# A change to a kernel

A Trainium2 kernel in raw Bass. Each change is traced through the code before it is run; then its result is given, and at the end why.

## The inputs

The reference program's inputs, by name, type and shape:

~~~text
x: float32 [32, 128, 128]
cond_64: float32 [32, 64]
mask_BxS_bf1: bool [32, 128]
L0_cond_wt: float32 [8, 128]
L0_cond_wg: float32 [8, 64]
L0_cond_w_gate: float32 [8, 128, 64]
L0_cond_w_up: float32 [8, 128, 64]
L0_cond_w_down: float32 [8, 64, 128]
L0_cond_sw_gate: float32 [128, 128]
L0_cond_sw_up: float32 [128, 128]
L0_cond_sw_down: float32 [128, 128]
L0_attn_W_qkv: float32 [128, 384]
L0_attn_b_qkv: float32 [384]
L0_attn_ln_w: float32 [128]
L0_attn_ln_b: float32 [128]
L0_cond2_g_norm: float32 [128]
L0_cond2_Wq: float32 [128, 1024]
L0_cond2_Wkv: float32 [128, 128]
L0_cond2_q_scale: float32 [64]
L0_cond2_k_scale: float32 [64]
L0_cond2_null_attn_bias: float32 [16]
L0_cond2_w0: float32 [1, 128]
L0_cond2_b0: float32 [128]
L0_cond2_g0: float32 [128]
L0_cond2_w1: float32 [128, 128]
L0_cond2_b1: float32 [128]
L0_cond2_g1: float32 [128]
L0_cond2_w2: float32 [128, 16]
L0_cond2_b2: float32 [16]
L0_cond2_Wout: float32 [1024, 128]
L0_cond2_g_out: float32 [128]
L0_ffn_w1_w: float32 [512, 128]
L0_ffn_w1_s: float32 [512]
L0_ffn_w2_w: float32 [512, 128]
L0_ffn_w2_s: float32 [512]
L0_ffn_h1_w: float32 [512, 512]
L0_ffn_h1_s: float32 [512]
L0_ffn_h2_w: float32 [512, 512]
L0_ffn_h2_s: float32 [512]
L0_ffn_w3_w: float32 [128, 512]
L0_ffn_w3_s: float32 [128]
~~~

## The kernel

This version passes the check below. Parts that the changes do not touch are left out, as marked.

~~~python
import concourse.bass as bass
from concourse import mybir
from contextlib import ExitStack
B, S, D = 32, 128, 128
GB = 4
NG = B // GB
GT = GB * S
E, EM = 8, 64
NC_ = E * EM // 128
NX = NC_ + 1
HEADS, DH = 16, 64
NP = HEADS // 2
NK = S + 1
HID = 512
NO = HID // 128
# ... lines 16 to 19 left out
ORDER = {
    "pe": """
        rw.0 sim.0 exp.0 sim.1 exp.1-2 sim.2 exp.3 sim.3 exp.4 down.0 PT.0 sim.4 zT.0 PT.1 sim.5 qkv.0 l1.0 PT.2
        sim.6 l1.1 PV.0 l1.2-3 l2.0 sim.7 PT.3 scores.0 l2.1 PT.4 sim.8 z.0 PT.5 l2.2 sim.9 l2.3 mix.0 PV.1 PT.6
        sim.10 l3.0 PT.7 sim.11 z.1 PV.2 sim.12 PV.3 PT.8 l3.1 z.2 PT.9 sim.13 l3.2-3 z.3 xnT.0 PT.10 sim.14
        PV.4 q.0-1 sim.15 PT.11 kv.0 qs.0 l4.0 qs.1 q.2-3 PT.12 q.4 qs.2 PV.5 qs.3 q.5 z.4 qs.4 q.6 qs.5 q.7
        qs.6 PT.13 qs.7 PT.14 z.5 PT.15 kT.0 PV.6-7 z.6-7
    """,
    "act": """
        xh.0 rw.0 exp.0-4 ex.0-2 PT.0 down.0 zT.0 ex.3 PT.1 qkv.0 l1.0-1 PT.2 l1.2-3 ex.4-5 PT.3 PV.0 l2.0-1
        PT.4 ex.6 PT.5 ex.7 l2.2 PV.1 PT.6 l2.3 ex.8 PT.7 ex.9 PV.2 ex.10 l3.0 PV.3 PT.8 l3.1 ex.11 PT.9 l3.2-3
# ... lines 31 to 37 stand in the diff
        max.12 xnT.0 inv.11 PT.10 sim.14 max.13 q.0 sim.15 inv.12 max.14 q.1 kv.0 inv.13 max.15 PT.11 l4.0
        inv.14 maskn.0 q.2-3 PT.12 inv.15 kT.0 q.4-7 ssq.0 PT.13-15 vs.0
    """,
    "pool": """
        zT.0 pn.0 bias.4 pn.1 bias.5 pn.2 bias.6 pn.3 bias.7-10 pn.4 bias.11 pn.5-7 bias.12 ln1.0 bias.13 xb.0
        pn.8-9 bias.14 ln2.0 pn.10-11 bias.15 pn.12-14 bias+.0 kv.0 pn.15 bias+.1-3 qn.0-3
    """,
    "sp": """
        rw.0 l4.0 maskn.0
    """,
}
def parsed(text):
    items = []
    for item in text.split():
        step, ks = item.split(".")
        first, *last = ks.split("-")
        items += [(step, k) for k in range(int(first), int(last[0] if last else first) + 1)]
# ... lines 55 to 61 stand in the diff
SHIFT = {"A": 1, "B": 0, "C": -1}
USES = {"rw": "M", "exp": "MMM", "down": "M", "qkv": "MMM", "scores": "M", "mix": "M", "xnT": "M",
        "kv": "M", "q": "M", "ssq": "", "kT": "M", "sim": "SS", "PT": "T", "PV": "T", "zT": "M",
        "l1": "MM", "l2": "M", "l3": "M", "l4": "M"}
BANKS = {"M": 3, "S": 2, "T": 2}
def uses(step, k):
    if step == "qs":
        return "S" if k == 0 else ""
    return "MM" if (step, k) == ("exp", NX - 1) else USES.get(step, "")
def stages_of(it):
    return [s for s in "ABC" if 0 <= it + SHIFT[s] < NG]
def bank_plan():
    last, plan = {}, {}
    for it in range(-1, NG + 1):
        active, turn, here = stages_of(it), {r: 0 for r in BANKS}, {}
        for step, k in ORDER["pe"]:
            for n, ring in enumerate(uses(step, k)):
                bank = (ring, turn[ring] % BANKS[ring])
# ... lines 80 to 82 left out
                here[step, k, n] = (bank, last.get(bank), it)
                last[bank] = (step, k, n, it)
        plan[it] = {u: (bank, before and (*before[:3], it - before[3])) for u, (bank, before, _) in here.items()}
    for it in range(LOOP, NG - 1):
# ... lines 87 to 89 left out
def layer_kernel(nc, a, out):
# ... lines 91 to 93 left out
    with ctx:
        def sb(name, shape, dt=fp32):
            return ctx.enter_context(nc.sbuf_tensor("sb_" + name, shape, dt))
        def sem(name):
            return ctx.enter_context(nc.semaphore("s_" + name))
        class Signal:
            def __init__(self, name, per_group):
                self.sem, self.per = sem(name), per_group
            def at(self, g, n):
                v = g * self.per + n
                return max(v, 0) if isinstance(v, int) else v
        xg, xh, xl = sb("xg", [128, GT]), sb("xh", [128, GT], f32r), sb("xl", [128, GT], f32r)
        xs = sb("xs", [128, GB, D])
# ... lines 107 to 113 left out
        wt, wgT, condT = sb("wt", [128, E]), sb("wgT", [64, E]), sb("condT", [64, B])
        pw1, pw2, pb2 = sb("pw1", [128, 128]), sb("pw2", [128, HEADS]), sb("pb2", [HEADS, 1])
        NCOL = 4 * NO + 8
        cols = sb("cols", [128, NCOL])
        w1s, w2s, h1s, h2s = (cols[:, NO * i:NO * i + NO] for i in range(4))
        bq, bk, gnorm, gout, qsc, ksc, nkey, nval = (cols[:, 4 * NO + i:4 * NO + i + 1] for i in range(8))
        NROW = 9 * 128 + 2 * DH + HEADS
        rows = sb("rows", [128, NROW])
        lnw, lnb, bv, w3s, pw0, pb0, pg0, pb1, pg1 = (rows[:, 128 * i:128 * i + 128] for i in range(9))
        nkey_r, nval_r = rows[:, 1152:1152 + DH], rows[:, 1152 + DH:1152 + 2 * DH]
        nbias = rows[:, 1152 + 2 * DH:NROW]
        mask = sb("mask", [128, GB, S], u8)
        ident = sb("ident", [128, 128])
# ... lines 127 to 138 stand in the diff
        gs = sb("gs", [128, 2, GT])
        hT = sb("hT", [128, NX, GT])
        yT, xnT = ([sb(name + n, [128, GT], f32r) for n in "hl"] for name in ("yT", "xnT"))
        qT, kT = hT[:, 0], hT[:, 1]
        v1, st = (gs[:, n].rearrange("p (b d) -> p b d", b=GB) for n in range(2))
        sq = hT[:, 0:2]
        ksq = hT[:, 2, 0:GB * DH].rearrange("p (b d) -> p b d", b=GB)
        kd = hT[:, 2].rearrange("p (b n d) -> p b n d", b=GB, n=2)
        kv, n1 = (hT[:, n].rearrange("p (b d) -> p b d", b=GB) for n in (3, 4))
        bs = sb("bs", [128, 3, GB, 6])
# ... lines 149 to 152 left out
        qs = sb("qs", [128, NP, GT])
        vz = sb("vz", [128, GB, 2, 3 * DH], f32r)
        ss, rk = sb("ss", [128, GB]), sb("rk", [128, GB])
        qss, rq = sb("qss", [128, GB * HEADS]), sb("rq", [128, GB * HEADS])
        kbd = sb("kbd", [128, GB, 2, NK])
        sm = sb("sm", [128, HEADS, NK])
        nmx, den, rden = sb("nmx", [128, HEADS]), sb("den", [128, HEADS]), sb("rden", [128, HEADS])
        pTh, pTl, oT = sb("pTh", [128, HEADS, S], f32r), sb("pTl", [128, HEADS, S], f32r), sb("oT", [128, NP, S])
        n3, zT = sb("n3", [128, GB, D]), [sb("zT" + n, [128, GT], f32r) for n in "hl"]
        al, hA, hB = sb("al", [128, 2, GT]), sb("hA", [128, NO, GT]), sb("hB", [128, NO, GT])
# ... lines 163 to 168 stand in the diff
        prev = hB[0:HEADS, 2, 0:2 * S]
        cg = hB[0:64, 3, 0:B * E]
        r1 = [hB[:, 1, 64 + B * i:64 + B * (i + 1)] for i in range(6)]
        turned_bias = sm[:, :, 0:S]
        wgu_raw = hT[:].rearrange("p c t -> p (c t)")[:, 0:2 * NX * 128].rearrange("p (n m) -> p n m", n=2)
# ... lines 174 to 180 stand in the diff
        pst = sb("pst", [128, 6])
        pmv = sb("pmv", [128, 2])
        prs = sb("prs", [128, 2])
        nkr = sb("nkr", [128, 3])
        banks = {(r, i): ctx.enter_context(nc.psum_tensor(f"ps_{r}{i}", [128, 512], fp32))
                 for r, n in BANKS.items() for i in range(n)}
        zbank = ctx.enter_context(nc.psum_tensor("ps_z", [128, 512], fp32))
        toeplitz = nc.dram_tensor("toeplitz", (HEADS, 2 * S), fp32, kind="Internal").ap()
        load = {n: sem("ld_" + n) for n in a if n not in ("x", "mask")}
        mask_loaded = Signal("mask_loaded", 16)
        s_toep, s_toepl = sem("toep_stored"), sem("bias_loaded")
        const = sem("const")
        pa, pd, pp, pg = sem("pro_act"), sem("pro_dve"), sem("pro_pe"), sem("pro_pool")
        x_loaded, xs_loaded = Signal("x_loaded", 16), Signal("xs_loaded", 16)
        xb_ready = Signal("xb_ready", 1)
        x1_in_b, x1_in_c = Signal("x1_in_b", 1), Signal("x1_in_c", 1)
        own_x = Signal("own_x", 4)
# ... lines 198 to 204 stand in the diff
        hidden = Signal("hidden", NX)
        parts_high, parts_low = {n: sem("high_" + n) for n in parts}, {n: sem("low_" + n) for n in parts}
        y_low, xn_low, z_low = Signal("y_low", 1), Signal("xn_low", 1), Signal("z_low", 1)
        y_psum, y_copied = Signal("y_psum", 1), Signal("y_copied", 1)
        qkv_psum, qk_copied, v_ready = Signal("qkv_psum", 3), Signal("qk_copied", 2), Signal("v_ready", 1)
        scores_psum, banded = Signal("scores_psum", 1), Signal("banded", 1)
        mix_psum = Signal("mix_psum", 1)
        mixed = Signal("mixed", 1)
        n2_ready, xn_psum, xn_copied = Signal("n2_ready", 1), Signal("xn_psum", 1), Signal("xn_copied", 1)
# ... lines 214 to 227 left out
        pv_psum, ot_copied = Signal("pv_psum", GB * 2), Signal("ot_copied", GB * 2)
        z_psum, n3_ready = Signal("z_psum", GB * 2), Signal("n3_ready", 1)
        zT_psum, zT_copied = Signal("zT_psum", 1), Signal("zT_copied", 1)
        l1_psum, silued, l1_ready = Signal("l1_psum", 2 * NO), Signal("silued", NO), Signal("l1_ready", NO)
        l2_psum, l2_ready = Signal("l2_psum", NO), Signal("l2_ready", NO)
        l3_psum, l3_ready = Signal("l3_psum", NO), Signal("l3_ready", NO)
        l4_psum, scaled, out_ready = Signal("l4_psum", 1), Signal("scaled", 1), Signal("out_ready", 1)
        stored = sem("stored")
        DRAINED = {}
# ... lines 237 to 243 stand in the diff
        DRAINED |= {("q", c, 0): (q_copied, c + 1) for c in range(NP)}
        DRAINED |= {("sim", p // 2, p % 2): (biased, p + 1) for p in range(GB * NP)}
        DRAINED |= {("PT", n, 0): (pt_low, n + 1) for n in range(4 * GB)}
        DRAINED |= {("PV", n, 0): (ot_copied, n + 1) for n in range(2 * GB)}
        for o in range(NO):
            DRAINED |= {("l1", o, 0): (silued, o + 1), ("l1", o, 1): (l1_ready, o + 1),
                        ("l2", o, 0): (l2_ready, o + 1), ("l3", o, 0): (l3_ready, o + 1)}
        def kind(it):
            return it if isinstance(it, int) else LOOP
        def bank(it, step, k, n=0):
            return banks[PLAN[kind(it)][step, k, n][0]]
        def drained_before(it, step, k, n=0):
# ... lines 256 to 258 left out
            signal, count = DRAINED[before[:3]]
# ... lines 260 to 273 left out
        def _(sp):
# ... lines 275 to 277 left out
            fetch("rows", rows[:], bass.AP(tensor=a["rows"].tensor, offset=0, ap=[[0, 128], [1, NROW]]))
# ... lines 279 to 292 left out
            sp.dma_start(turned_bias, bass.AP(tensor=toeplitz.tensor, offset=0,
                                        ap=[[1, 128], [2 * S, HEADS], [1, S]])).then_inc(s_toepl, 16)
# ... lines 295 to 301 left out
            def load_x(it, g, k):
                sp.wait_ge(x_low.sem, x_low.at(g, 0))
                sp.dma_start(xg[:], a["xT"][:, bass.ds(g * GT, GT)]).then_inc(x_loaded.sem, 16)
                sp.wait_ge(own_x.sem, own_x.at(g, 0))
                sp.dma_start(xs[:], a["x"][bass.ds(g * GB, GB), :, :].rearrange("b p f -> p b f"))\
                    .then_inc(xs_loaded.sem, 16)
            def load_mask(it, g, k):
                first = g * GT if isinstance(g, int) else sp.snap(g * GT)
                sp.wait_ge(mask_row.sem, mask_row.at(g, 0))
                sp.dma_start(mask[:].rearrange("p b s -> p (b s)"),
                             a["mask"][bass.ds(first, GT)].unsqueeze(0).broadcast_to([128, GT]))\
                    .then_inc(mask_loaded.sem, 16)
            def store(it, g, k):
                sp.wait_ge(out_ready.sem, out_ready.at(g, 1))
                sp.dma_start(out[bass.ds(g * GB, GB), :, :].rearrange("b p f -> p b f"), res[:]).then_inc(stored, 16)
            iterations(sp, ORDER["sp"], {"rw": load_x, "maskn": load_mask, "l4": store})
            sp.wait_ge(stored, 16 * NG)
        @block.gpsimd
        def _(pool):
            pool.memset(ident[:], 0.0)
            pool.memset(band[:], 1.0 / 64.0)
            pool.memset(sel_raw, 0.0)
            pool.memset(ones[:], 1.0)
            pool.memset(eps[:], LN_EPS)
            pool.memset(mhalf[:], -0.5)
            pool.memset(kbd[:], 0.0)
            pool.memset(prev, -BIG)
            pool.memset(flip, 0.0)
            pool.iota(pi[:], [[0, 1]], base=S - 1, channel_multiplier=-1).then_inc(const, 1)
            pool.wait_ge(const, 1)
            pool.affine_select(ident[:], ident[:], [[-1, 128]], ALU.not_equal, 1.0, base=0, channel_multiplier=1)
# ... lines 333 to 340 stand in the diff
            pool.wait_ge(const, 2)
            pool.affine_select(band[:], band[:], [[-1, 128]], ALU.is_ge, 0.0, base=SPAN - 1, channel_multiplier=1)\
                .then_inc(const, 1)
            def power(out_, var, base, add, gate):
                pool.wait_ge(pd, gate)
                pool.tensor_scalar(prs[:, 0:1], var, add, 1.0, ALU.add, ALU.mult).then_inc(pg, 1)
                pool.wait_ge(pg, base)
                pool.tensor_tensor(out_, prs[:, 0:1], mhalf[:, 0:1], ALU.pow).then_inc(pg, 1)
            power(prs[:, 1:2], pmv[:, 1:2], 1, LN_EPS, 4)
            power(prs[:, 1:2], pmv[:, 1:2], 3, LN_EPS, 9)
            pool.wait_ge(pd, 15)
            pool.tensor_tensor(nkr[:, 2:3], nkr[:, 1:2], mhalf[:, 0:1], ALU.pow).then_inc(pg, 1)
            pool.wait_ge(load["rows"], 16)
            pool.tensor_copy(biasm[:, :, 0], nbias).then_inc(pg, 1)
# ... lines 355 to 364 left out
            ln1, ln2, ln3 = (rsqrt(w, s, n) for w, s, n in ((0, "x", 1), (1, "x", 2), (2, "z", 1)))
            def add_lnb(it, g, k):
                pool.wait_ge(xs_loaded.sem, xs_loaded.at(g, 16))
                pool.tensor_tensor(xs[:], xs[:], lnb.unsqueeze(1).broadcast_to([128, GB, D]), ALU.add)\
# ... lines 369 to 376 left out
            def bias(it, g, j):
# ... lines 378 to 380 left out
                pool.tensor_tensor(biasm[:, heads, 1:NK], bias0[:, heads],
                                   maskn[:, j // 4].unsqueeze(1).broadcast_to([128, 4, S]), ALU.add)\
                    .then_inc(bias_ready.sem, 1)
            def p_norm(it, g, j):
                heads = slice(j % 4 * 4, j % 4 * 4 + 4)
                pool.wait_ge(rden_ready.sem, rden_ready.at(g, j + 1))
                pool.tensor_tensor(sm[:, heads, 1:NK], sm[:, heads, 1:NK],
                                   rden[:, heads].unsqueeze(2).broadcast_to([128, 4, S]), ALU.mult)\
                    .then_inc(p_normed.sem, 1)
            iterations(pool, ORDER["pool"], {"xb": add_lnb, "ln1": ln1, "ln2": ln2, "kv": k_norm, "qn": q_norm,
                                             "pn": p_norm, "bias": bias,
                                             "bias+": bias, "zT": ln3})
        @block.scalar
        def _(act):
            for n in range(2):
# ... lines 396 to 398 left out
                act.activation(ph[2], banks["S", 0][:, 0:128], ACT.Copy).then_inc(pa, 1)
            act.wait_ge(pp, 4)
            act.wait_ge(load["pb2"], 16)
            act.activation(prev[:, 0:S], banks["S", 1][0:HEADS, 0:S], ACT.Identity, bias=pb2[:]).then_inc(pa, 1)
            act.wait_ge(load["wg"], 16)
            act.wait_ge(load["wu"], 16)
            act.activation(wgu[0][:], wgu_raw, ACT.Copy).then_inc(w_high, 1)
            act.wait_ge(pd, 19)
            act.activation(rt[1], rt[0], ACT.Exp).then_inc(pa, 1)
            for n in range(4):
                act.wait_ge(pp, 6 + n)
                act.activation(bias0[:, 4 * n:4 * n + 4].rearrange("p h s -> p (h s)"),
                               banks["ST"[n // 2], n % 2][:], ACT.Copy).then_inc(pa, 1)
            def weights_high(*names):
                for n in names:
                    act.wait_ge(load[n], 16)
                    act.activation(parts[n][0][:], raw[n], ACT.Copy).then_inc(parts_high[n], 1)
            def expert(it, g, c):
                if kind(it) == -1 and c == NX - 1:
                    weights_high("wqkv", "wkv2", "wq2", "w12")
                act.wait_ge(expert_psum.sem, expert_psum.at(g, 3 * c + 1))
                act.wait_ge(mix_psum.sem, mix_psum.at(g, 0))
                act.wait_ge(hidden.sem, hidden.at(g, max(c - 1, 0)))
                act.activation(gs[:, c % 2], bank(it, "exp", c, 0)[:], ACT.Copy).then_inc(gate_copied.sem, 1)
            def x_split(it, g, k):
                act.wait_ge(x_loaded.sem, x_loaded.at(g, 16))
                act.wait_ge(expert_psum.sem, expert_psum.at(g, 0))
                act.activation(xh[:], xg[:], ACT.Copy).then_inc(x_high.sem, 1)
# ... lines 427 to 433 stand in the diff
                act.activation(yT[0][:], bank(it, "down", 0)[:], ACT.Copy).then_inc(y_copied.sem, 1)
            def qk(it, g, k):
                for n, (dst, b) in enumerate(((qT, bq), (kT, bk))):
                    act.wait_ge(qkv_psum.sem, qkv_psum.at(g, n + 1))
                    act.wait_ge(scores_psum.sem, scores_psum.at(g, 0))
                    act.activation(dst, bank(it, "qkv", 0, n)[:], ACT.Identity, bias=b).then_inc(qk_copied.sem, 1)
            def xn(it, g, k):
                act.wait_ge(xn_psum.sem, xn_psum.at(g, 1))
                act.wait_ge(kv_psum.sem, kv_psum.at(g, 0))
                act.wait_ge(q_psum.sem, q_psum.at(g, 0))
                act.activation(xnT[0][:], bank(it, "xnT", 0)[:], ACT.Copy, scale=gnorm).then_inc(xn_copied.sem, 1)
            def q_tile(it, g, c):
                act.wait_ge(q_psum.sem, q_psum.at(g, c + 1))
                act.wait_ge(ssq_psum.sem, ssq_psum.at(g, max(c - 1, 0)))
                act.activation(sq[:, c % 2], bank(it, "q", c)[:], ACT.Square).then_inc(q_squared.sem, 1)
            def kT_copy(it, g, k):
                act.wait_ge(kT_psum.sem, kT_psum.at(g, 1))
                act.wait_ge(sim_psum.sem, sim_psum.at(g, 0))
                src = bank(it, "kT", 0)[:].rearrange("p (b s) -> p b s", b=GB)
                act.activation(kbd[0:64, :, 0, 1:NK], src[0:64], ACT.Copy, scale=ksc[0:64])
                act.activation(kbd[64:128, :, 1, 1:NK], src[64:128], ACT.Copy, scale=ksc[64:128])\
                    .then_inc(kT_copied.sem, 1)
            def exp(it, g, j):
                act.wait_ge(max_ready.sem, max_ready.at(g, j + 1))
                for h in range(j % 4 * 4, j % 4 * 4 + 4):
                    ins = act.activation(sm[:, h], sm[:, h], ACT.Exp, bias=nmx[:, h:h + 1], accum_out=den[:, h:h + 1])
                ins.then_inc(exps.sem, 1)
            def pt_copy(it, g, j):
# ... lines 462 to 464 left out
                act.activation(pTh[:, heads].rearrange("p h s -> p (h s)"), bank(it, "PT", j)[:], ACT.Copy)\
                    .then_inc(pt_high.sem, 1)
            def ot_copy(it, g, n):
# ... lines 468 to 470 left out
                act.activation(oT[:, pairs].rearrange("p c s -> p (c s)"), bank(it, "PV", n)[:],
                               ACT.Identity, bias=nval).then_inc(ot_copied.sem, 1)
            def zT_copy(it, g, k):
                act.wait_ge(zT_psum.sem, zT_psum.at(g, 1))
                act.wait_ge(l1_psum.sem, l1_psum.at(g, 0))
                act.activation(zT[0][:], bank(it, "zT", 0)[:], ACT.Copy, scale=gout).then_inc(zT_copied.sem, 1)
            def silu(it, g, o):
                act.wait_ge(l1_psum.sem, l1_psum.at(g, 2 * o + 1))
                act.wait_ge(l1_ready.sem, l1_ready.at(g, max(o - 1, 0)))
                act.activation(al[:, o % 2], bank(it, "l1", o, 0)[:], ACT.Silu, scale=w1s[:, o:o + 1])\
                    .then_inc(silued.sem, 1)
            def gelu2(it, g, o):
                act.wait_ge(l2_psum.sem, l2_psum.at(g, o + 1))
                act.wait_ge(l3_psum.sem, l3_psum.at(g, 0))
                act.activation(hB[:, o], bank(it, "l2", o)[:], ACT.Gelu, scale=h1s[:, o:o + 1]).then_inc(l2_ready.sem, 1)
            def gelu3(it, g, o):
                act.wait_ge(l3_psum.sem, l3_psum.at(g, o + 1))
                act.wait_ge(l2_psum.sem, l2_psum.at(g, NO))
                act.activation(hA[:, o], bank(it, "l3", o)[:], ACT.Gelu, scale=h2s[:, o:o + 1]).then_inc(l3_ready.sem, 1)
            act.wait_ge(load["cols"], 16)
            iterations(act, ORDER["act"], {"xh": x_split, "rw": rw_copy, "exp": expert, "down": y_copy, "qkv": qk,
                                           "xnT": xn, "q": q_tile, "kT": kT_copy,
                             "ex": exp, "PT": pt_copy, "PV": ot_copy, "zT": zT_copy,
                             "l1": silu, "l2": gelu2, "l3": gelu3})
        @block.vector
        def _(dve):
            done = [0]
            def link(ins):
                done[0] += 1
                ins.then_inc(pd, 1)
                dve.wait_ge(pd, done[0])
            def te(t):
                return t.rearrange("p (b e) -> p b e", e=E)
            def over(t):
                return t.unsqueeze(2).broadcast_to([128, B, E])
# ... lines 506 to 510 left out
            dve.tensor_copy(sel[:].rearrange("e c m -> e (c m)"), sel_raw).then_inc(w_low, 1)
            link(dve.scalar_tensor_tensor(ph[3], pw0, pos[:], pb0, ALU.mult, ALU.add))
            link(dve.bn_stats(pst[:], ph[3]))
            link(dve.bn_aggr(pmv[:], pst[:]))
            dve.wait_ge(load["condT"], 16)
            dve.wait_ge(load["wgT"], 16)
            link(dve.tensor_tensor(cg.rearrange("p (b e) -> p b e", e=E), condT[:].unsqueeze(2).broadcast_to([64, B, E]),
                                   wgT[:].unsqueeze(1).broadcast_to([64, B, E]), ALU.mult))
            dve.wait_ge(pg, 2)
            link(dve.tensor_scalar(ph[0], ph[3], pmv[:, 0:1], prs[:, 1:2], ALU.subtract, ALU.mult))
            link(dve.tensor_tensor(ph[0], ph[0], pg0, ALU.mult))
            dve.wait_ge(pp, 2)
            link(dve.tensor_tensor(ph[3], banks["S", 1][:, 0:128], pb1, ALU.add))
            link(dve.bn_stats(pst[:], ph[3]))
            link(dve.bn_aggr(pmv[:], pst[:]))
            dve.wait_ge(pg, 4)
            link(dve.tensor_scalar(ph[0], ph[3], pmv[:, 0:1], prs[:, 1:2], ALU.subtract, ALU.mult))
            link(dve.tensor_tensor(ph[0], ph[0], pg1, ALU.mult))
            link(dve.tensor_tensor(nks, nkey_r, nkey_r, ALU.mult))
            link(dve.tensor_reduce(nkr[:, 0:1], nks, AX, ALU.add))
            dve.wait_ge(load["cols"], 16)
            link(dve.tensor_scalar(nkr[:, 1:2], nkr[:, 0:1], 1e-24, None, ALU.max))
            link(dve.tensor_copy(nkr[:, 0:1], nkey))
            dve.wait_ge(pg, 5)
            for b in range(GB):
                for n in range(2):
                    half = slice(64 * n, 64 * n + 64)
# ... lines 538 to 543 stand in the diff
            dve.wait_ge(w_low, 3)
            dve.wait_ge(pp, 5)
            link(dve.tensor_scalar(lgt, banks["M", 0][:, 0:B * E], 0.5, None, ALU.mult))
            link(dve.tensor_reduce(r1[0], te(lgt), AX, ALU.max))
            link(dve.tensor_tensor(te(rt[0]), te(lgt), over(r1[0]), ALU.subtract))
            dve.wait_ge(pa, 6)
            link(dve.tensor_reduce(r1[1], te(rt[1]), AX, ALU.add))
            link(dve.reciprocal(r1[2], r1[1]))
            link(dve.tensor_tensor(te(rt[2]), te(rt[1]), over(r1[2]), ALU.mult))
            rank = prank[:].unsqueeze(1).broadcast_to([128, B, E])
            def pick(scores, top, onehot):
                link(dve.tensor_reduce(top, te(scores), AX, ALU.max))
                link(dve.tensor_tensor(te(rt[3]), te(scores), over(top), ALU.is_equal))
                link(dve.tensor_tensor(te(rt[3]), te(rt[3]), rank, ALU.mult))
                link(dve.tensor_reduce(r1[5], te(rt[3]), AX, ALU.max))
                link(dve.tensor_tensor(te(onehot), rank, over(r1[5]), ALU.is_equal))
            pick(rt[2], r1[3], rt[4])
            link(dve.scalar_tensor_tensor(rt[5], rt[4], -4.0, rt[2], ALU.mult, ALU.add))
            pick(rt[5], r1[4], rt[6])
            link(dve.tensor_tensor(r1[0], r1[3], r1[4], ALU.add))
            link(dve.tensor_scalar(r1[0], r1[0], 1e-20, None, ALU.add))
            link(dve.reciprocal(r1[1], r1[0]))
# ... lines 566 to 571 stand in the diff
            def weights_low(*names):
                for n in names:
                    dve.wait_ge(parts_high[n], 1)
                    dve.tensor_tensor(parts[n][1][:], raw[n], parts[n][0][:].bitcast(fp32), ALU.subtract)\
                        .then_inc(parts_low[n], 1)
            def low(dst, src, high, scale, signal):
                if scale is None:
                    dve.tensor_tensor(dst, src, high.bitcast(fp32), ALU.subtract).then_inc(signal.sem, 1)
                else:
                    dve.scalar_tensor_tensor(dst, src, scale, high.bitcast(fp32), ALU.mult, ALU.subtract)\
                        .then_inc(signal.sem, 1)
            def y_split(it, g, k):
                dve.wait_ge(y_copied.sem, y_copied.at(g, 1))
                dve.wait_ge(qkv_psum.sem, qkv_psum.at(g, 0))
                low(yT[1][:], bank(it, "down", 0)[:], yT[0][:], None, y_low)
            def xn_split(it, g, k):
# ... lines 588 to 590 left out
                low(xnT[1][:], bank(it, "xnT", 0)[:], xnT[0][:], gnorm, xn_low)
            def z_split(it, g, k):
                dve.wait_ge(zT_copied.sem, zT_copied.at(g, 1))
                dve.wait_ge(l1_psum.sem, l1_psum.at(g, 0))
                low(zT[1][:], bank(it, "zT", 0)[:], zT[0][:], gout, z_low)
            def expert(it, g, c):
# ... lines 597 to 601 left out
                dve.wait_ge(expert_psum.sem, expert_psum.at(g, 3 * c + 2))
# ... lines 603 to 606 left out
                dve.wait_ge(xn_psum.sem, xn_psum.at(g, 0))
                if c < NC_:
                    dve.tensor_tensor(gs[:, c % 2], bank(it, "exp", c, 1)[:], gs[:, c % 2], ALU.mult)\
                        .then_inc(upped.sem, 1)
                    dve.wait_ge(expert_psum.sem, expert_psum.at(g, 3 * c + 3))
                    dve.wait_ge(upped.sem, upped.at(g, c + 1))
                    dve.tensor_tensor(hT[:, c], bank(it, "exp", c, 2)[:], gs[:, c % 2], ALU.mult)\
                        .then_inc(hidden.sem, 1)
                else:
                    dve.tensor_tensor(hT[:, c], bank(it, "exp", c, 1)[:], gs[:, c % 2], ALU.mult)\
# ... lines 617 to 632 stand in the diff
                dve.tensor_tensor(v1, bank(it, "qkv", 0, 2)[:].rearrange("p (b d) -> p b d", b=GB), row4(bv), ALU.add)\
                    .then_inc(v_ready.sem, 1)
            def banding(it, g, k):
                dve.wait_ge(scores_psum.sem, scores_psum.at(g, 1))
                dve.wait_ge(mix_psum.sem, mix_psum.at(g, 0))
                dve.tensor_tensor(st, bank(it, "scores", 0)[:].rearrange("p (b s) -> p b s", b=GB),
                                  band[:].unsqueeze(1).broadcast_to([128, GB, S]), ALU.mult).then_inc(banded.sem, 1)
            def stats(src, which, chn, g, n, var):
                for b in range(GB):
                    ins = dve.bn_stats(bs[:, which, b], src[:, b])
# ... lines 643 to 648 left out
            def norm(dst, src, which, signal):
                for b in range(GB):
                    ins = dve.tensor_scalar(dst[:, b], src[:, b], mv[:, which, b, 0:1], rstd[:, which, b:b + 1],
                                            ALU.subtract, ALU.mult)
                ins.then_inc(signal.sem, 1)
            def mix_stats(it, g, k):
                dve.wait_ge(mix_psum.sem, mix_psum.at(g, 1))
                stats(bank(it, "mix", 0)[:].rearrange("p (b d) -> p b d", b=GB), 0, own_x, g, 0, ln_var["x"])
            def ln_1(it, g, k):
# ... lines 658 to 660 left out
                norm(n1, bank(it, "mix", 0)[:].rearrange("p (b d) -> p b d", b=GB), 0, mixed)
# ... lines 662 to 666 left out
                dve.tensor_tensor(x1[:, 0], n1, xs[:], ALU.add).then_inc(own_x.sem, 1)
# ... lines 668 to 681 left out
            def keys(it, g, k):
                dve.wait_ge(kv_psum.sem, kv_psum.at(g, 1))
                dve.tensor_copy(kv.rearrange("p b d -> p (b d)"), bank(it, "kv", 0)[:]).then_inc(kv_copied.sem, 1)
# ... lines 685 to 690 left out
            def values_split(it, g, k):
                v = kv[:, :, DH:2 * DH]
                dve.tensor_tensor(v, v, nval_r.unsqueeze(1).broadcast_to([128, GB, DH]), ALU.subtract)\
# ... lines 694 to 699 left out
                dve.tensor_tensor(vl, v, vh.bitcast(fp32), ALU.subtract).then_inc(v_shifted.sem, 1)
            def q_copy(it, g, c):
                dve.wait_ge(q_squared.sem, q_squared.at(g, c + 1))
                dve.wait_ge(sim_psum.sem, sim_psum.at(g, 0))
                dve.tensor_scalar(qs[:, c], bank(it, "q", c)[:], qsc, None, ALU.mult).then_inc(q_copied.sem, 1)
            def mask_scores(it, g, k):
                dve.wait_ge(mask_loaded.sem, mask_loaded.at(g, 16))
                dve.wait_ge(bias_ready.sem, bias_ready.at(g, 0))
                dve.tensor_scalar(maskn[:], mask[:], -1.0, BIG, ALU.add, ALU.mult).then_inc(mask_row.sem, 1)
            def keys_normed(it, g, k):
                dve.wait_ge(k_rnorm.sem, k_rnorm.at(g, 1))
                dve.wait_ge(kT_psum.sem, kT_psum.at(g, 0))
                for n in range(2):
                    ins = dve.tensor_tensor(kd[:, :, n], kv[:, :, 0:DH], rk[:].unsqueeze(2).broadcast_to([128, GB, DH]),
                                            ALU.mult)
                ins.then_inc(k_normed.sem, 1)
            def q_sums(it, g, k):
                dve.wait_ge(ssq_psum.sem, ssq_psum.at(g, NP))
                dve.wait_ge(biased.sem, biased.at(g, 0))
                dve.tensor_scalar(qss[:], bank(it, "qs", 0)[:, 0:GB * HEADS], 1.0 / SCALE ** 2, 1e-24 / SCALE ** 2,
                                  ALU.mult, ALU.max).then_inc(ssq_copied.sem, 1)
            def score(it, g, j):
# ... lines 722 to 725 left out
                for m in range(2):
                    dve.wait_ge(sim_psum.sem, sim_psum.at(g, 2 * j + m + 1))
                    for n in range(2):
                        h = 4 * (j % 4) + 2 * m + n
                        ins = dve.scalar_tensor_tensor(sm[:, h], bank(it, "sim", j, m)[:, n * NK:(n + 1) * NK],
# ... lines 731 to 741 left out
            def pt_split(it, g, j):
# ... lines 743 to 745 left out
                dve.tensor_tensor(pTl[:, heads].rearrange("p h s -> p (h s)"), bank(it, "PT", j)[:],
                                  pTh[:, heads].bitcast(fp32).rearrange("p h s -> p (h s)"), ALU.subtract)\
# ... lines 748 to 757 left out
            def gated(it, g, o):
# ... lines 759 to 761 left out
                dve.scalar_tensor_tensor(hA[:, o], bank(it, "l1", o, 1)[:], w2s[:, o:o + 1], al[:, o % 2],
                                         ALU.mult, ALU.mult).then_inc(l1_ready.sem, 1)
            def result(it, g, k):
                dve.wait_ge(l4_psum.sem, l4_psum.at(g, 1))
                dve.wait_ge(stored, g * 16)
                dve.tensor_tensor(res[:], bank(it, "l4", 0)[:].rearrange("p (b d) -> p b d", b=GB), row4(w3s), ALU.mult)\
                    .then_inc(scaled.sem, 1)
                dve.wait_ge(scaled.sem, scaled.at(g, 1))
                dve.wait_ge(x1_in_c.sem, x1_in_c.at(g, 1))
                dve.tensor_tensor(res[:], res[:], x1[:, 2], ALU.add).then_inc(out_ready.sem, 1)
            iterations(dve, ORDER["dve"], {
# ... lines 773 to 779 stand in the diff
            pe.wait_ge(const, 3)
            pe.wait_ge(load["pw1"], 16)
            pe.wait_ge(load["pw2"], 16)
            for n in range(2):
                pe.wait_ge(pa, 1 + 2 * n)
                pe.transpose(banks["S", 0][:, 0:128], ph[1], ident[:]).then_inc(pp, 1)
                pe.wait_ge(pa, 2 + 2 * n)
                if n == 0:
                    pe.matmul(banks["S", 1][:, 0:128], ph[2], pw1[:], start=True, stop=True).then_inc(pp, 1)
                else:
                    pe.matmul(banks["S", 1][0:HEADS, 0:S], pw2[:], ph[2], start=True, stop=True).then_inc(pp, 1)
# ... lines 791 to 793 left out
            pe.matmul(banks["M", 0][:, 0:B * E], ones[:], cg, start=True, stop=True)
            for b in range(B):
                ins = pe.matmul(banks["M", 0][:, b * E:(b + 1) * E], xT[:, b * S:(b + 1) * S], wt[:],
# ... lines 797 to 803 left out
            def three(ps, w, x, start=True, stop=True):
                for n, (i, j) in enumerate(((0, 0), (0, 1), (1, 0))):
                    ins = pe.matmul(ps, w[i], x[j], start=start and n == 0, stop=stop and n == 2)
                return ins
            def free(it, step, k, n=0, *data):
                events = {signal: SHIFT[STAGE[step]] * signal.per + count for signal, count in data}
                drained = drained_before(it, step, k, n)
                if drained is not None:
                    signal, count = drained
                    events[signal] = max(count, events.get(signal, count))
                for signal, count in events.items():
                    pe.wait_ge(signal.sem, signal.at(it, count))
                return bank(it, step, k, n)
            pe.wait_ge(w_low, 3)
            waited = set()
            def weights(*names):
                for n in names:
                    if n not in waited:
                        waited.add(n)
                        pe.wait_ge(*((parts_low[n], 1) if n in parts else (load[n], 16)))
            def expert(it, g, c):
                cut = slice(c * 128, (c + 1) * 128)
                for n in range(2):
# ... lines 827 to 839 stand in the diff
                ps = free(it, "down", 0, 0, (hidden, 1))
                for c in range(NX):
                    if c > 0:
                        pe.wait_ge(hidden.sem, hidden.at(g, c + 1))
                    ins = pe.matmul(ps[:], wd[:, c], hT[:, c], start=(c == 0), stop=(c == NX - 1))
                ins.then_inc(y_psum.sem, 1)
            def qkv(it, g, k):
                weights("wqkv")
                for n in range(2):
                    three(free(it, "qkv", 0, n, (y_low, 1))[:], [w[:, n * D:(n + 1) * D] for w in wqkv],
                          [y[:] for y in yT]).then_inc(qkv_psum.sem, 1)
                ps = free(it, "qkv", 0, 2)
                for b in range(GB):
                    ins = three(ps[:, b * D:(b + 1) * D], [y[:, b * S:(b + 1) * S] for y in yT],
                                [w[:, 2 * D:3 * D] for w in wqkv])
                ins.then_inc(qkv_psum.sem, 1)
            def scores(it, g, k):
                ps = free(it, "scores", 0, 0, (qk_copied, 2))
                for b in range(GB):
                    cut = slice(b * S, (b + 1) * S)
                    ins = pe.matmul(ps[:, cut], kT[:, cut], qT[:, cut], start=True, stop=True)
                ins.then_inc(scores_psum.sem, 1)
            def mix(it, g, k):
                ps = free(it, "mix", 0, 0, (v_ready, 1), (banded, 1))
                for b in range(GB):
                    ins = pe.matmul(ps[:, b * D:(b + 1) * D], st[:, b], v1[:, b], start=True, stop=True)
                ins.then_inc(mix_psum.sem, 1)
            def turn(it, step, src, ready, g, signal):
                ps = free(it, step, 0, 0, (ready, 1))
                for b in range(GB):
                    ins = pe.transpose(ps[:, b * S:(b + 1) * S], src(b), ident[:])
                ins.then_inc(signal.sem, 1)
            def xn_turn(it, g, k):
                turn(it, "xnT", lambda b: n1[:, b], n2_ready, g, xn_psum)
            def kv_proj(it, g, k):
                weights("wkv2")
                ps = free(it, "kv", 0, 0, (xn_low, 1))
                for b in range(GB):
                    ins = three(ps[:, b * 128:(b + 1) * 128], [x[:, b * S:(b + 1) * S] for x in xnT], [w[:] for w in wkv2])
                ins.then_inc(kv_psum.sem, 1)
            def q_proj(it, g, c):
                weights("wq2")
                three(free(it, "q", c, 0, (xn_low, 1))[:], [w[:, c * 128:(c + 1) * 128] for w in wq2], [x[:] for x in xnT])\
                    .then_inc(q_psum.sem, 1)
            def q_sum(it, g, c):
                ps = free(it, "qs", 0) if c == 0 else bank(it, "qs", 0)
                pe.wait_ge(q_squared.sem, q_squared.at(g, c + 1))
                for b in range(GB):
                    ins = pe.matmul(ps[:, b * HEADS + 2 * c:b * HEADS + 2 * c + 2], sq[:, c % 2, b * S:(b + 1) * S],
# ... lines 889 to 892 left out
            def sim(it, g, j):
                k = j // 4
                for m in range(2):
                    pe.matmul(free(it, "sim", j, m, (kT_copied, 1), (q_copied, NP))[:, 0:2 * NK],
                              qs[:, 2 * (j % 4) + m, k * S:(k + 1) * S], kbd[:, k].rearrange("p n s -> p (n s)"), start=True, stop=True).then_inc(sim_psum.sem, 1)
            def p_turn(it, g, j):
                ps = free(it, "PT", j, 0, (p_normed, j + 1))
                for h in range(4):
                    ins = pe.transpose(ps[:, h * S:(h + 1) * S], sm[:, j % 4 * 4 + h, 1:NK], ident[:])
                ins.then_inc(pt_psum.sem, 1)
            def pv(it, g, n):
                ps = free(it, "PV", n, 0, (v_shifted, 1), (pt_low, 2 * n + 2))
                for odd in range(2):
                    values = [vz[:, n // 2, i, DH * (1 - odd):DH * (3 - odd)] for i in range(2)]
                    probs = [p[:, n % 2 * 8 + odd:n % 2 * 8 + 8:2] for p in (pTh, pTl)]
                    ins = three(ps[:].rearrange("p (h s) -> p h s", h=4), values, probs, start=odd == 0, stop=odd == 1)
# ... lines 909 to 918 left out
            def z_turn(it, g, k):
                turn(it, "zT", lambda b: n3[:, b], n3_ready, g, zT_psum)
            def layer1(it, g, o):
                weights("w12")
                for n in range(2):
                    first = n * HID + o * 128
                    three(free(it, "l1", o, n, (z_low, 1))[:], [w[:, first:first + 128] for w in w12], [z[:] for z in zT])\
                        .then_inc(l1_psum.sem, 1)
            def layer(step, w, src, ready, signal):
                def part(it, g, o):
                    weights("h1", "h2")
                    ps = free(it, step, o, 0, (ready, 1 if o == 0 else NO))
                    for c in range(NO):
                        if o == 0 and c > 0:
                            pe.wait_ge(ready.sem, ready.at(g, c + 1))
                        ins = pe.matmul(ps[:], w[:, c, o * 128:(o + 1) * 128], src[:, c], start=(c == 0), stop=(c == NO - 1))
                    ins.then_inc(signal.sem, 1)
                return part
            def layer4(it, g, k):
                weights("w3")
                ps = free(it, "l4", 0, 0, (l3_ready, NO))
                for b in range(GB):
                    for c in range(NO):
                        ins = pe.matmul(ps[:, b * D:(b + 1) * D], hA[:, c, b * S:(b + 1) * S], w3[:, c],
                                        start=(c == 0), stop=(c == NO - 1))
                ins.then_inc(l4_psum.sem, 1)
            iterations(pe, ORDER["pe"], {
                "rw": rw_turn, "exp": expert, "down": down, "qkv": qkv, "scores": scores, "mix": mix, "xnT": xn_turn,
                "kv": kv_proj, "q": q_proj, "qs": q_sum, "kT": k_turn, "sim": sim, "PT": p_turn, "PV": pv,
                "z": z_proj, "zT": z_turn, "l1": layer1, "l2": layer("l2", h1, hA, l1_ready, l2_psum),
                "l3": layer("l3", h2, hB, l2_ready, l3_psum), "l4": layer4})
def kernel(**inputs):
# ... lines 951 to 961 left out
    wexp = lambda w, s: np.concatenate([w.transpose(1, 0, 2).reshape(D, E * EM), s], axis=1)
    arrays = {
        "x": x,
        "xT": x.reshape(B * S, D).T,
        "mask": i["mask_BxS_bf1"].reshape(B * S),
# ... lines 967 to 977 left out
        "wd": tiles(np.concatenate([L["cond_w_down"].reshape(E * EM, D), L["cond_sw_down"]])),
# ... lines 979 to 987 left out
    out = nc.dram_tensor("out_y", (B, S, D), mybir.dt.float32, kind="ExternalOutput").ap()
# ... lines 989 to 991 left out
~~~

## The check

Each version is built for the chip and then run in the instruction-level simulator with its race detector on. The run must end, and the outputs must be finite and agree with the reference within bounds. A version can fail by a data race, a semaphore race, a deadlock, NaN or inf, wrong values, a read of memory that it has not written, or a refusal by the build. The simulator fills memory that was never written with NaN and refuses most reads of bytes that still belong to an earlier tile.

## Change 1, to the kernel above

~~~diff
--- before.py
+++ after.py
@@ -31,7 +31,7 @@
         xnT.0 PT.10 ex.12 q.0 PV.4 q.1 ex.13 PT.11 q.2 ex.14 q.3 PT.12 ex.15 q.4-7 PV.5 PT.13-15 kT.0 PV.6-7
     """,
     "dve": """
-        rw.0 xl.0 ln3.0 rwl.0 sim.0 exp.0 sim.1 exp.1-2 max.0 sim.2 exp.3 max.1-2 inv.0 sim.3 exp.4 zT.0 inv.1
+        rw.0 xl.0 ln3.0 sim.0 exp.0 sim.1 exp.1-2 max.0 sim.2 exp.3 max.1-2 inv.0 sim.3 exp.4 zT.0 inv.1
         max.3 inv.2 sim.4 down.0 zl.0 PT.0 inv.3 sim.5 move1.0 PT.1 max.4 qkv.0 l1.0 max.5 l1.1-2 sim.6 PT.2
         l1.3 inv.4 move2.0 max.6 sim.7 inv.5 PT.3 scores.0 max.7 sim.8 PT.4 max.8 inv.6 sim.9 PT.5 inv.7 mix.0
         max.9 sim.10 PT.6 sim.11 inv.8 max.10 inv.9 PT.7 ln1.0 inv.10 sim.12 max.11 ln2.0 PT.8 sim.13 PT.9
@@ -55,7 +55,7 @@
     return items
 ORDER = {engine: parsed(text) for engine, text in ORDER.items()}
 STAGE = {s: "A" for s in ("rw", "exp", "down", "qkv", "scores", "mix", "xnT", "kv", "q", "qs", "ssq", "qn", "kT",
-                          "bias+", "maskn", "xb", "ln1", "ln2", "xh", "xl", "rwl", "vs")}
+                          "bias+", "maskn", "xb", "ln1", "ln2", "xh", "xl", "vs")}
 STAGE |= {s: "B" for s in ("bias", "sim", "max", "ex", "inv", "pn", "PT", "PV", "z", "move2")}
 STAGE |= {s: "C" for s in ("ln3", "zT", "zl", "l1", "l2", "l3", "l4", "move1")}
 LOOP = 2
@@ -127,12 +127,12 @@
         band = sb("band", [128, 128])
         halves = sb("halves", [128, 2])
         ones = sb("ones", [64, 128])
-        sel = sb("sel", [E, NC_, 128], f32r)
+        sel = sb("sel", [128, NC_, 128], f32r)
         eps = sb("eps", [128, GB])
         mhalf = sb("mhalf", [128, 16])
-        route = sb("route", [128, B * E])[:]
-        rg = sb("rg", [128, GB * E])
-        wTh, wTl = sb("wTh", [E, GT], f32r), sb("wTl", [E, GT], f32r)
+        route2 = sb("route2", [128, B, 2, E], f32r)
+        rg = sb("rg", [128, (GB - 1) * 2 * E + 128])
+        wT = sb("wT", [128, GT], f32r)
         bias0 = sb("bias0", [128, HEADS, S])
         biasm = sb("biasm", [128, HEADS, NK])
         maskn = sb("maskn", [128, GB, S])
@@ -163,6 +163,7 @@
         res = sb("res", [128, GB, D])
         xT = qs[:].rearrange("p c t -> p (c t)")
         lgt, *rt = (hA[:, i // 2, i % 2 * 256:(i % 2 + 1) * 256] for i in range(8))
+        route = rt[1]
         ph = [hB[:, 0, 128 * i:128 * i + 128] for i in range(4)]
         nks = hB[:, 1, 0:DH]
         flip = hB[:, 1, 256:384]
@@ -174,7 +175,7 @@
         raw = {"wqkv": n3[:].rearrange("p b d -> p (b d)")[:, 0:3 * D], "wq2": oT[:].rearrange("p c s -> p (c s)"),
                "wkv2": res[:].rearrange("p b d -> p (b d)")[:, 0:2 * DH], "w12": al[:].rearrange("p n t -> p (n t)")}
         parts = {"wqkv": wqkv, "wq2": wq2, "wkv2": wkv2, "w12": w12}
-        sel_raw = xs[0:E].rearrange("p b d -> p (b d)")
+        sel_raw = xs[:].rearrange("p b d -> p (b d)")
         prank = sb("prank", [128, E])
         pos = sb("pos", [128, 1])
         pi = sb("pi", [128, 1], mybir.dt.int32)
@@ -198,7 +199,6 @@
         rw_taken, rw_psum, rw_turned = Signal("rw_taken", 1), Signal("rw_psum", 1), Signal("rw_turned", 1)
         expert_psum = Signal("expert_psum", 3 * NX - 1)
         x_high, x_low, w_high, w_low = Signal("x_high", 1), Signal("x_low", 1), sem("w_high"), sem("w_low")
-        rw_low = Signal("rw_low", 1)
         gate_copied = Signal("gate_copied", NX)
         leaked = Signal("leaked", NX)
         upped = Signal("upped", NC_)
@@ -237,7 +237,7 @@
         for c in range(NX):
             DRAINED |= {("exp", c, 0): (gate_copied, c + 1), ("exp", c, 2): (hidden, c + 1),
                         ("exp", c, 1): (upped, c + 1) if c < NC_ else (hidden, c + 1)}
-        DRAINED |= {("rw", 0, 0): (rw_low, 1), ("down", 0, 0): (y_low, 1),
+        DRAINED |= {("rw", 0, 0): (rw_turned, 1), ("down", 0, 0): (y_low, 1),
                     ("qkv", 0, 0): (qk_copied, 1), ("qkv", 0, 1): (qk_copied, 2), ("qkv", 0, 2): (v_ready, 1), ("scores", 0, 0): (banded, 1), ("mix", 0, 0): (mixed, 1),
                     ("xnT", 0, 0): (xn_low, 1), ("kv", 0, 0): (kv_copied, 1), ("qs", 0, 0): (ssq_copied, 1),
                     ("kT", 0, 0): (kT_copied, 1), ("zT", 0, 0): (z_low, 1), ("l4", 0, 0): (scaled, 1)}
@@ -333,8 +333,9 @@
             pool.affine_select(flip, flip, [[1, 128]], ALU.not_equal, 1.0, base=1 - S, channel_multiplier=1)
             pool.affine_select(band[:], band[:], [[1, 128]], ALU.is_ge, 0.0, base=0, channel_multiplier=-1)
             sel_4d = sel_raw.rearrange("e (c a m) -> e c a m", c=NC_, a=2)
-            pool.affine_select(sel_4d, sel_4d,
-                               [[-2, NC_], [-1, 2], [0, EM]], ALU.not_equal, 1.0, base=0, channel_multiplier=1)
+            for first in (0, E):
+                pool.affine_select(sel_4d, sel_4d,
+                                   [[-2, NC_], [-1, 2], [0, EM]], ALU.not_equal, 1.0, base=-first, channel_multiplier=1)
             for e in range(E):
                 pool.memset(prank[:, e:e + 1], float(E - e))
             pool.tensor_copy(pos[:], pi[:]).then_inc(const, 1)
@@ -427,7 +428,7 @@
             def rw_copy(it, g, k):
                 act.wait_ge(rw_psum.sem, rw_psum.at(g, 1))
                 act.wait_ge(expert_psum.sem, expert_psum.at(g, 0))
-                act.activation(wTh[:], bank(it, "rw", 0)[0:E], ACT.Copy).then_inc(rw_turned.sem, 1)
+                act.activation(wT[0:2 * E], bank(it, "rw", 0)[0:2 * E], ACT.Copy).then_inc(rw_turned.sem, 1)
             def y_copy(it, g, k):
                 act.wait_ge(y_psum.sem, y_psum.at(g, 1))
                 act.wait_ge(qkv_psum.sem, qkv_psum.at(g, 0))
@@ -538,6 +539,8 @@
                     ins = dve.tensor_scalar(kbd[half, b, n, 0:1], nkr[half, 0:1], nkr[half, 2:3], ksc[half],
                                             ALU.mult, ALU.mult)
             link(ins)
+            dve.memset(rg[:], 0.0)
+            dve.memset(wT[:].bitcast(fp32), 0.0)
             dve.memset(vz[:].bitcast(fp32), 0.0).then_inc(w_low, 1)
             dve.wait_ge(w_high, 1)
             dve.tensor_tensor(wgu[1][:], wgu_raw, wgu[0][:].bitcast(fp32), ALU.subtract).then_inc(w_low, 1)
@@ -566,6 +569,8 @@
             link(dve.tensor_tensor(route, rt[4], rt[6], ALU.add))
             link(dve.tensor_tensor(route, route, rt[2], ALU.mult))
             link(dve.tensor_tensor(te(route), te(route), over(r1[1]), ALU.mult))
+            link(dve.tensor_copy(route2[:, :, 0], te(route)))
+            link(dve.tensor_tensor(route2[:, :, 1], te(route), route2[:, :, 0].bitcast(fp32), ALU.subtract))
             own_k, own_v, own_z = Signal("own_k", 2), Signal("own_v", 2), Signal("own_z", 1)
             def row4(r):
                 return r.unsqueeze(1).broadcast_to([128, GB, D])
@@ -617,16 +622,13 @@
                         .then_inc(hidden.sem, 1)
             def rw_take(it, g, k):
                 dve.wait_ge(rw_psum.sem, rw_psum.at(g, 0))
-                dve.tensor_copy(rg[:], route[:, bass.ds(g * GB * E, GB * E)]).then_inc(rw_taken.sem, 1)
+                dve.tensor_copy(rg[:, 0:GB * 2 * E],
+                                route2[:].bitcast(fp32).rearrange("p b n e -> p (b n e)")[:, bass.ds(g * GB * 2 * E, GB * 2 * E)])\
+                    .then_inc(rw_taken.sem, 1)
             def x_split(it, g, k):
                 dve.wait_ge(x_high.sem, x_high.at(g, 1))
                 dve.wait_ge(expert_psum.sem, expert_psum.at(g, 0))
                 dve.tensor_tensor(xl[:], xg[:], xh[:].bitcast(fp32), ALU.subtract).then_inc(x_low.sem, 1)
-            def rw_split(it, g, k):
-                dve.wait_ge(rw_turned.sem, rw_turned.at(g, 1))
-                dve.wait_ge(expert_psum.sem, expert_psum.at(g, 0))
-                dve.tensor_tensor(wTl[:], bank(it, "rw", 0)[0:E], wTh[:].bitcast(fp32), ALU.subtract)\
-                    .then_inc(rw_low.sem, 1)
             def values(it, g, k):
                 dve.wait_ge(qkv_psum.sem, qkv_psum.at(g, 3))
                 dve.wait_ge(mix_psum.sem, mix_psum.at(g, 0))
@@ -773,7 +775,7 @@
                 "rw": rw_take, "exp": expert, "qkv": values, "scores": banding, "mix": mix_stats, "ln1": ln_1, "ln2": ln_2,
                 "kv": keys, "kT": keys_normed, "q": q_copy, "ssq": q_sums, "maskn": mask_scores, "move1": move_to_c,
                 "move2": move_to_b, "sim": score, "max": maxima, "inv": sums_inverse, "PT": pt_split,
-                "xl": x_split, "vs": values_split, "down": y_split, "xnT": xn_split, "zl": z_split, "rwl": rw_split,
+                "xl": x_split, "vs": values_split, "down": y_split, "xnT": xn_split, "zl": z_split,
                 "ln3": z_stats, "zT": ln_z, "l1": gated, "l4": result})
         @block.tensor
         def _(pe):
@@ -827,13 +829,12 @@
                     three(free(it, "exp", c, n, (x_low, 1))[:], [w[:, n, cut] for w in wgu], (xh[:], xl[:]))\
                         .then_inc(expert_psum.sem, 1)
                 if c < NC_:
-                    ps = free(it, "exp", c, 2, (rw_low, 1))
-                    pe.matmul(ps[:], sel[:, c], wTh[:], start=True, stop=False)
-                    pe.matmul(ps[:], sel[:, c], wTl[:], start=False, stop=True).then_inc(expert_psum.sem, 1)
+                    ps = free(it, "exp", c, 2, (rw_turned, 1))
+                    pe.matmul(ps[:], sel[:, c], wT[:], start=True, stop=True).then_inc(expert_psum.sem, 1)
             def rw_turn(it, g, k):
                 ps = free(it, "rw", 0, 0, (rw_taken, 1))
                 for b in range(GB):
-                    ins = pe.transpose(ps[0:E, b * S:(b + 1) * S], rg[:, b * E:(b + 1) * E], ident[:])
+                    ins = pe.transpose(ps[:, b * S:(b + 1) * S], rg[:, b * 2 * E:b * 2 * E + 128], ident[:])
                 ins.then_inc(rw_psum.sem, 1)
             def down(it, g, k):
                 weights("wd")
~~~

### Trace

1. Hunks in order.
 - ORDER and STAGE: `rwl` leaves the "dve" queue and stage A.
 - Buffers: `sel` grows from E to 128 partitions. `route` becomes an alias of `rt[1]`. New are `route2` [128, 32, 2, 8] f32r, `rg` [128, 176], and one `wT` [128, 512] for `wTh`/`wTl`.
 - `sel_raw` covers all 128 partitions of `xs`.
 - Signal `rw_low` goes; `DRAINED["rw",0,0]` becomes `(rw_turned, 1)`.
 - Pool: the `affine_select` on `sel_4d` becomes a loop of two, bases 0 and -8.
 - ACT: `rw_copy` writes `wT[0:16]`.
 - DVE: memsets of `rg` and `wT`; two linked instructions fill `route2`; `rw_take` copies 64 columns; `rw_split` goes.
 - PE: one matmul with K=128 replaces two; the transpose reads 128 columns and fills 128 partitions.

2. Does the alias `route = rt[1]` destroy live data? `lgt, *rt` gives `rt[1]` = slice i=2 = `hA[:, 1, 0:256]`. Its printed readers are `reduce(r1[1], te(rt[1]))` and `rt[2] = rt[1]*over(r1[2])`, both linked before `route` is written. `rt[4]`, `rt[6]` and `rt[2]` are slices 5, 7 and 3, and are disjoint from it. `over(r1[1])` lives in `hB[:, 1]`. After the last product, `route2` is filled by two linked instructions that read `route`. The later overwrite of `hA` by `gated` is on DVE, behind those links. Closed.

3. Layout of `route2`: per batch, 8 high then 8 low, so 16 floats. For g=0, `rw_take` reads 0:64; for g=3, 192:256; for g=7, 448:512 of 512. Source and destination are 64 wide. The low part subtracts `route2[:, :, 0].bitcast(fp32)`, whose producer is linked just before. Closed.

4. Does the transpose read bytes nobody wrote? `rg[:, b*16 : b*16+128]` is 0:128 for b=0 and 48:176 for b=3; the tile is (4-1)*16+128 = 176 wide. Columns 64..175 come from `dve.memset(rg[:], 0.0)`, columns 0..63 from `rw_take`. PE waits `rw_taken`, raised by a DVE instruction much later than the memset, with many `dve.wait_ge(pd, done[0])` between. Output row p of batch b is `rg[t, b*16+p]`, so rows 0..15 are that batch's high and low weights. Rows 16..127 hold other batches or zero and are not copied. Closed.

5. `wT`: the memset fills 128 partitions with zero, and ACT overwrites 0:16 after `rw_psum` reaches 1, which follows PE, which follows `rw_taken`, which follows the memset on DVE. Overwriting for the next group waits `expert_psum.at(g, 0)`, that is, all 3*NX-1 = 14 increments of the previous group. The matmul therefore sums 16 live rows and 112 zero rows; the zeros in `wT` meet finite `sel`, provided that `sel_raw` was zeroed on 128 partitions, which `pool.memset(sel_raw, 0.0)` now does. Closed.

6. Waits that went with `rw_split`: it waited `rw_turned` and `expert_psum.at(g,0)` on DVE and gave `rw_low`. Its reader, the third expert matmul, now waits `(rw_turned, 1)`, and ACT is the only reader left of that bank, so the new `DRAINED` entry names the real last reader. ACT's copy comes after `rw_psum`, and PE reaches `exp.0` after `rw.0`; no cycle appears. Closed.

7. Space per partition: `sel` stays at 4*128*4 = 2048 bytes; `wTh`+`wTl` 4096 becomes 2048; `route` 1024 becomes `route2` 2048; `rg` 128 becomes 704. The total falls by 448 bytes. Closed.

8. `sel_raw` on all of `xs`: the load of `xs` already overwrote partitions 0..7 of it, so its ordering against the `sel` copy was already needed. The sp lines that would hold that wait are left out, as is the DVE wait before the copy of `sel_raw`; nothing printed changes either.

9. Values of the selector: with base 0 the fill is where p - 2c - a = 0, rows 0..7; with base -8 it is rows 8..15 with the same (c, a). Each output row in chunk c, half a, receives high plus low of expert 2c+a. The numbers are right if the two instructions take effect in order.

10. Are those two instructions ordered? The new code is `for first in (0, E): pool.affine_select(sel_4d, sel_4d, ...)`. The second reads and writes exactly the bytes that the first writes, all 512 columns of 128 partitions, and no `then_inc` or `wait_ge` stands between them. The next increment is on `pool.tensor_copy(pos[:], pi[:])`, raising `const` to 2, after both.

11. Could queue order on this engine cover it? The Trainium skill's GPSIMD page says consecutive Pool instructions are no barrier between the cores, and that completion gates only what waits on a semaphore. Core k keeps the same 16 partitions in both instructions, so on silicon the same core would do both shares in turn; that softens the hazard on the chip. The check, however, includes a race detector, which asks for something that orders the accesses.

12. What does the kernel itself do at equal places? `band` has two selects in place: the first after `const` 1, then `pool.wait_ge(const, 2)`, then the second, whose `.then_inc(const, 1)` gives 3 for PE. That second wait has no other printed use on Pool than to separate the two selects of `band`. The memsets of `ident`, `flip`, `band` and `sel_raw` are separated from their selects by `const` 1. In `power`, `prs[:, 0:1]` is written, `pg` is raised and waited for, then read. On DVE the chained steps of the prologue go through `link`, and `expert` waits `upped` between its two products. So printed read-after-write pairs on one engine carry a wait; the new pair in `sel_4d` is the exception. The suspicion stays open.

13. Other new neighbours: `dve.memset(rg)` and `dve.memset(wT)` write different tiles from each other and from `vz`, and their later readers are ordered by steps 4 and 5. `route2` halves are linked. These give no second fault.

14. Weighing: the arithmetic, bounds, space and cross-engine signals all hold. What remains is the unsynchronised read-after-write and write-after-write on `sel_raw` between two Pool selects, present on every schedule and met in the prologue. The forecast is that the race detector reports it; the chance of a pass rests on the detector accepting same-core Pool order.

Verdict before the run: it fails with a data race (chance of passing: 17 in 100).

### Result

The version failed with a data race.

~~~text
RaceCondition: Single-core race (core 0)
READ(sb_xs) without proper synchronization with prior op WRITE(sb_xs) which is Pool instruction #19, but this READ is only synchronized with Pool instructions through #15.
Prior Instruction I-156 :  PL TensorScalarAffineSelect out=[dt.float32@sb_xs_set:[[512, 128], [1, 512]]] in=[R[Pool_val_1065353216_157], dt.float32@sb_xs_set:[[512, 128], [1, 512]]] base=0 pattern=[[-2, 4], [-1, 2], [0, 64]] channel_multiplier=1 compare_op=AluOpType.not_equal fill_value=nan 
Current Instruction I-159 :  PL TensorScalarAffineSelect out=[dt.float32@sb_xs_set:[[512, 128], [1, 512]]] in=[R[Pool_val_1065353216_160], dt.float32@sb_xs_set:[[512, 128], [1, 512]]] base=-8 pattern=[[-2, 4], [-1, 2], [0, 64]] channel_multiplier=1 compare_op=AluOpType.not_equal fill_value=nan 
  F
~~~

## Trying a fix

Step 10 found it: I-159 (base=-8) reads `sb_xs`, written by I-156 (base=0), Pool instruction #19, while I-159 is synchronized only through #15. The repair needs a completion wait between them; a semaphore of its own leaves the counts of `const` and `pg` alone.

~~~diff
--- before.py
+++ after.py
@@ -191,5 +191,5 @@
         mask_loaded = Signal("mask_loaded", 16)
         s_toep, s_toepl = sem("toep_stored"), sem("bias_loaded")
-        const = sem("const")
+        const, sel_set = sem("const"), sem("sel_set")
         pa, pd, pp, pg = sem("pro_act"), sem("pro_dve"), sem("pro_pe"), sem("pro_pool")
         x_loaded, xs_loaded = Signal("x_loaded", 16), Signal("xs_loaded", 16)
@@ -336,5 +336,7 @@
             for first in (0, E):
                 pool.affine_select(sel_4d, sel_4d,
-                                   [[-2, NC_], [-1, 2], [0, EM]], ALU.not_equal, 1.0, base=-first, channel_multiplier=1)
+                                   [[-2, NC_], [-1, 2], [0, EM]], ALU.not_equal, 1.0, base=-first, channel_multiplier=1)\
+                    .then_inc(sel_set, 1)
+                pool.wait_ge(sel_set, first // E + 1)
             for e in range(E):
                 pool.memset(prank[:, e:e + 1], float(E - e))
~~~

The first select raises `sel_set` to 1 and Pool waits for it before the second; the second raises it to 2, also awaited before `const` reaches 2. Both accesses are ordered and no other count moves. The extra semaphore takes the place of the removed `rw_low`. The remaining risk is a second fault behind the first, likeliest around the left-out ordering of the wider `sel_raw` or the new `wT` and `route2`; the printed waits cover the rest. Chance of passing: 86 in 100.

The patched version passed the check.

The run confirms that a completion wait between the two selects closes the fault and that no second fault showed behind it in the simulator; the patched version was not run on a chip. It cures the fault and keeps all of the change. The loop's second wait gives the selects no further order, since the wait for `const` 2 covers the second one; it only holds back the `prank` memsets on Pool.

## Why change 1 failed

The deciding rule, shown by the message: Pool program order alone does not order a read after an earlier Pool write for the detector; a wait or an explicit drain must. In the kernel before the change, a single select touched `sel_4d`, so there was no pair of selects, and the wait for `const` 1 ordered that select after `pool.memset(sel_raw, 0.0)`.

The hazard on the GPSIMD page is a read of partitions that a different core wrote. Both selects start at partition 0 and cover all 128, so each core meets the same 16 partitions in both, and harm on a chip is not shown.

The trace in hindsight. The forecast of the trace was right. Steps 10 to 12 decided it, by setting the new pair against `band`, whose selects have a wait between them. Step 11 holds: cores are counted from the operand's start partition, which is the same in both selects, so each core keeps its 16 partitions, and the detector still asks for a wait. Step 8 rested on left-out lines. The patched version settles the simulator's view of steps 2 to 6, not the chip's.

To carry over. When a change makes a Pool instruction read bytes that an earlier Pool instruction writes, as when one in-place instruction is split into two, check that an increment on the write or on a later Pool compute instruction is waited for before the read, or that an explicit Pool drain stands between them, since the detector does not count Pool program order.
